# A change to a kernel

A Trainium2 kernel in raw Bass. Each change is traced through the code before it is run; then its result is given, and at the end why.

## The inputs

The reference program's inputs, by name, type and shape:

~~~text
x: float32 [4096, 512]
adj: float32 [4096, 4096]
L0_gnn_weight: float32 [512, 512]
L0_gnn_linear_i: float32 [1, 8, 64]
L0_gnn_linear_j: float32 [1, 8, 64]
L1_gnn_Wks: float32 [8, 512, 64]
L1_gnn_Wqs: float32 [8, 512, 64]
L1_gnn_Wvs: float32 [8, 512, 64]
L1_gnn_Wo: float32 [8, 64, 512]
~~~

## The kernel

This version passes the check below. Parts that the changes do not touch are left out, as marked.

~~~python
import math
from contextlib import ExitStack
import numpy as np
import concourse.bass as bass
from concourse import mybir
F32 = mybir.dt.float32
BF16 = mybir.dt.bfloat16
I32 = mybir.dt.int32
U16 = mybir.dt.uint16
F16 = mybir.dt.float16
F8 = mybir.dt.float8e4
U32 = mybir.dt.uint32
# ... lines 13 to 15 left out
ds = bass.ds
P = 128
N = 4096
D = 512
H = 8
F = D // H
KB = D // P
NT = N // P
CW = 512
C = N // CW
TC = CW // P
U = C * H
PIECES = N // CW
VG = 2 * F + 2
VA = 2 * F + 1
BIG = 2.0 ** 56
STEEP = 2.0 ** 60
VSCALE = 4096.0
PSHIFT = 8.0 * 25 * math.log(2.0)
# ... lines 35 to 40 stand in the diff
class Chain:
    def __init__(self, eng, sem):
        self.eng, self.sem, self.base, self.n = eng, sem, 0, 0
    def at(self, base):
        self.base, self.n = base, 0
    def __call__(self, ins):
        self.n += 1
        ins.then_inc(self.sem, 1)
        self.eng.wait_ge(self.sem, self.base + self.n)
def gate(eng, passed):
    eng.sem_inc(passed, 1)
class Space:
    def __init__(self, nc, ctx, tag):
        self.nc, self.ctx, self.tag = nc, ctx, tag
    def sb(self, name, shape, dt):
        return self.ctx.enter_context(self.nc.sbuf_tensor(f"{self.tag}_{name}", shape, dt))
    def ps(self, name, shape, dt):
        return self.ctx.enter_context(self.nc.psum_tensor(f"{self.tag}_{name}", shape, dt))
    def sem(self, name):
        return self.ctx.enter_context(self.nc.semaphore(f"{self.tag}_{name}"))
def make_constants(nc, k):
    with ExitStack() as ctx:
        s = Space(nc, ctx, "c")
        made = s.sem("made")
        block = ctx.enter_context(nc.Block())
        @block.gpsimd
        def _(pool):
            nc.gpsimd.memset(k.identf[:], 0.0).then_inc(made, 1)
            pool.wait_ge(made, 1)
            nc.gpsimd.affine_select(out=k.identf[:], in_=k.identf[:], compare_op=ALU.not_equal, fill=1.0, base=0,
                                    pattern=[[-1, P]], channel_multiplier=1).then_inc(made, 1)
        @block.vector
        def _(dve):
            dve.wait_ge(made, 2)
            hi = float(np.float16(8 * IDENTITY_BIAS))
            nc.vector.tensor_copy(k.identb[:], k.identf[:])
            nc.vector.tensor_copy(k.identh[:], k.identf[:])
            nc.vector.tensor_scalar(k.bias_hi[:], k.identf[:], hi, None, ALU.mult)
            nc.vector.tensor_scalar(k.bias_lo[:], k.identf[:], 8 * IDENTITY_BIAS - hi, None, ALU.mult)
            nc.vector.tensor_scalar(k.offdiag[:], k.identf[:], -1.0, 1.0, ALU.mult, ALU.add)
            nc.vector.tensor_scalar(k.edgediag[:], k.identf[:], EDGE, None, ALU.mult)
            nc.vector.memset(k.ones[:], 1.0)
            nc.vector.memset(k.minus_big[:], -BIG)
def project_gat(nc, k, x, weight, linear_i, linear_j, scr):
    with ExitStack() as ctx:
# ... lines 86 to 88 left out
        wl = s.sb("wl", [P, D], F32)
        w2 = s.sb("w2", [P, KB, 2 * H], F32)
        xs = s.sb("xs", [P, 2, TC, D], F32)
        xT = s.sb("xT", [P, 2, KB, CW], F32)
        wh = s.sb("wh", [P, NT, D], F32)
# ... lines 94 to 97 left out
        turned = s.ps("turned", [P, 2, D], F32)
# ... lines 99 to 102 left out
        folded, chain = s.sem("folded"), s.sem("chain")
        t_done, t_copied = s.sem("t_done"), s.sem("t_copied")
# ... lines 105 to 107 left out
        block = ctx.enter_context(nc.Block())
        x_c = x.rearrange("(n p) d -> p n d", p=P)
        @block.sync
        def _(sp):
            sp.dma_start(w[:], weight.rearrange("(k p) n -> p k n", p=P)).then_inc(loaded_w, 16)
            for n, lin_dram in enumerate((linear_i, linear_j)):
                sp.dma_start(lin[:, n, :], lin_dram.rearrange("a h f -> (a h f)").partition_broadcast(P)).then_inc(loaded_w, 16)
            sp.dma_start(xs[:, 0], x_c[:, 0:TC, :]).then_inc(loaded_x[0], 16)
            sp.dma_start(xs[:, 1], x_c[:, TC:2 * TC, :]).then_inc(loaded_x[1], 16)
            with sp.Fori(0, C // 2 - 1) as i:
                for b in range(2):
                    sp.wait_ge(t_done, TC * (2 * i + b + 1))
                    sp.dma_start(xs[:, b], x_c[:, ds((2 * i + b + 2) * TC, TC), :]).then_inc(loaded_x[b], 16)
            sp.wait_ge(aT_copied, C + 1)
            sp.dma_start(scr.a_i[:, :], aT[0:H, :]).then_inc(stored, 16)
            sp.wait_ge(topped, 2)
            sp.dma_start(scr.top_a[:, :], topT[:]).then_inc(stored, 16)
            sp.dma_start(scr.top_wh[:, :], top[:]).then_inc(stored, 16)
            sp.wait_ge(stored, 48)
# ... lines 127 to 188 left out
        def _(act):
            act.sem_inc(wh_copied, 3)
            with act.Fori(0, C // 2) as i:
                for b in range(2):
                    for t in range(TC):
                        n = TC * (2 * i + b) + t
                        act.wait_ge(wh_done, n + 1)
                        nc.scalar.copy(wh[:, ds(n, 1), :].rearrange("p a d -> p (a d)"), ps_wh[:, t % 2, :]).then_inc(wh_copied, 1)
                        nc.scalar.copy(aij[:, ds(n, 1), :].rearrange("p a d -> p (a d)"), ps_a[:, t % 2, 0:2 * H]).then_inc(wh_copied, 1)
            act.wait_ge(wh_copied, 2 * NT + 3)
            act.dma_start(scr.wh[:, :, :], wh[:]).then_inc(wh_stored, 16)
            act.wait_ge(wh_stored, 16)
def build_tables(nc, k, adj, scr):
    with ExitStack() as ctx:
        s = Space(nc, ctx, "b")
        tops = s.sb("tops", [P, P + 2 * H], F32)
        shift = s.sb("shift", [P, NT, H], F32)
# ... lines 206 to 212 left out
        wh = s.sb("wh", [P, 4, D], F32)
        prod = s.sb("prod", [P, 4, D], F32)
        tab = s.sb("tab", [P, 2, H, 2, VG], F16)
        loaded, chain, exped = s.sem("loaded"), s.sem("chain"), s.sem("exped")
        ready = s.sem("ready")
        ld = [s.sem(f"ld{i}") for i in range(2)]
        mult, high, low, stored = s.sem("mult"), s.sem("high"), s.sem("low"), [s.sem("stored0"), s.sem("stored1")]
        passed = s.sem("passed")
# ... lines 221 to 224 left out
        turned = s.ps("turned", [P, 2, TC, CW], BF16)
        adj_in = [s.sem(f"adj_in{i}") for i in range(4)]
        cast, masked, t_done, copied = (s.sem(n) for n in ("cast", "masked", "t_done", "copied"))
        row_out = [s.sem("row_out0"), s.sem("row_out1")]
        col_out = [s.sem("col_out0"), s.sem("col_out1")]
        block = ctx.enter_context(nc.Block())
# ... lines 231 to 283 left out
        def _(dve):
# ... lines 285 to 306 left out
            for i in range(0, NT // 2):
# ... lines 308 to 314 left out
                for b in range(2):
                    t = 2 * i + b
                    dve.wait_ge(ld[b], 16 * (i + 1))
                    for z in range(2):
                        nc.vector.tensor_tensor(prod[:, 2 * b + z, :].rearrange("p (h f) -> p h f", f=F),
                                                wh[:, b, :].rearrange("p (h f) -> p h f", f=F),
                                                vg[:, z, ds(t, 1), :].rearrange("p a h -> p h a").to_broadcast([P, H, F]),
                                                ALU.mult).then_inc(mult, 1)
                    for z in range(2):
                        dve.wait_ge(high, 2 * t + z + 1)
                        nc.vector.tensor_tensor(tab[:, b, :, z, F + 1:2 * F + 1], prod[:, 2 * b + z, :].rearrange("p (h f) -> p h f", f=F),
                                                tab[:, b, :, z, 0:F], ALU.subtract).then_inc(low, 1)
        @block.scalar
        def _(act):
            act.sem_inc(col_out[0], 16)
            act.sem_inc(col_out[1], 16)
            act.sem_inc(stored[0], 16)
            act.sem_inc(stored[1], 16)
            act.wait_ge(chain, 4)
            nc.scalar.activation(vf[:, 0], shift[:], ACT.Exp).then_inc(exped, 1)
            nc.scalar.activation(vf[:, 1], shift[:], ACT.Exp, scale=SLOPE).then_inc(exped, 1)
            act.wait_ge(chain, 9)
# ... lines 337 to 339 left out
            for i in range(0, NT // 2):
                for b in range(4):
                    g = 4 * i + b
                    act.wait_ge(t_done, g + 1 + 2)
                    act.wait_ge(col_out[b % 2], 16 * (2 * i + b // 2 + 1))
                    nc.scalar.copy(colm[:, b % 2], turned[:, b % 2], saturate=False).then_inc(copied, 1)
                for b in range(2):
                    t = 2 * i + b
                    act.wait_ge(stored[b], 16 * (i + 1))
                    for z in range(2):
                        nc.scalar.copy(tab[:, b, :, z, F:F + 1], vh[:, z, ds(t, 1), :].rearrange("p a h -> p h a"))
                        nc.scalar.copy(tab[:, b, :, z, 2 * F + 1:VG], vl[:, z, ds(t, 1), :].rearrange("p a h -> p h a"))
                        act.wait_ge(mult, 2 * t + z + 1)
                        nc.scalar.copy(tab[:, b, :, z, 0:F], prod[:, 2 * b + z, :].rearrange("p (h f) -> p h f", f=F)).then_inc(high, 1)
        @block.tensor
        def _(pe):
            pe.sem_inc(copied, 2)
            for i in range(0, G // 4):
                for b in range(4):
                    g = 4 * i + b
                    pe.wait_ge(cast, g + 1)
                    pe.wait_ge(copied, g + 1)
                    for jt in range(TC):
                        for it in range(TC):
# ... lines 364 to 370 stand in the diff
    with ExitStack() as ctx:
        s = Space(nc, ctx, "g")
        strip = s.sb("strip", [P, 2, NT, CW], F8)
        vals = s.sb("vals", [P, 2, NT, 2 * VG], F16)
        arow = s.sb("arow", [P, 2, CW], F32)
        step = s.sb("step", [P, RING, 4, CW], F8)
        pos = s.sb("pos", [P, RING, 4, CW], F8)
# ... lines 378 to 404 stand in the diff
            def load_half(h, b, half):
                tiles = slice(half * NT // 2, (half + 1) * NT // 2)
                sp.dma_start(vals[:, b, tiles], scr.gat_v[h, :, tiles, :]).then_inc(vals_in[half][b], 16)
# ... lines 408 to 417 left out
            for g in range(PIECES // 2, PIECES):
                load_piece(0, g)
# ... lines 420 to 426 stand in the diff
                    sp.wait_ge(neg_made, QUADS * u)
                    gate(sp, passed)
                    for g in range(PIECES):
                        load_piece(c + 1, g)
                if u + 2 < U:
                    sp.wait_ge(multiplied, QUADS * u + QUADS // 2)
                    load_half((h + 2) % H, b, 0)
                    sp.wait_ge(act_stepped, QUADS * (u + 1))
                    sp.wait_ge(own_stepped, QUADS * (u + 1))
# ... lines 436 to 444 stand in the diff
                u, j = n // QUADS, n % QUADS
                h, b = u % H, u % 2
                if j == 0:
                    act.wait_ge(rows_in[b], 16 * (u // 2 + 1))
                if n >= RING:
                    act.wait_ge(pos_made, n - RING + 1)
                for t in range(4):
                    if t != OWN:
                        ins = nc.scalar.activation(step[:, n % RING, t, :], arow[:, b, :], ACT.Sigmoid, scale=STEEP,
                                                   bias=k.steep[:, h, 4 * j + t:4 * j + t + 1], saturate=False)
                ins.then_inc(act_stepped, 1)
        @block.vector
        def _(dve):
# ... lines 458 to 460 left out
            def own_step(n):
# ... lines 462 to 467 left out
                nc.vector.tensor_scalar(step[:, n % RING, OWN, :], arow[:, b, :], k.a_j[:, 4 * j + OWN, h:h + 1], 0.0,
                                        ALU.add, ALU.is_gt, saturate=False).then_inc(own_stepped, 1)
            def positive(n):
# ... lines 471 to 476 left out
                if n >= RING:
                    dve.wait_ge(multiplied, n - RING + 1)
# ... lines 479 to 486 left out
            def evacuate(u):
                c, h, b = u // H, u % H, u % 2
                dve.wait_ge(multiplied, QUADS * (u + 1))
                nc.vector.tensor_tensor(scaled[:], acc[:, b, :, 0:2 * VG].rearrange("p q (z v) -> p q z v", z=2),
                                        k.row_factors[:, c * TC:(c + 1) * TC, h, :].unsqueeze(3).to_broadcast([P, TC, 2, VG]),
# ... lines 492 to 530 stand in the diff
                positive(n)
                if n + 1 < U * QUADS:
                    own_step(n + 1)
# ... lines 534 to 557 stand in the diff
                u, j = n // QUADS, n % QUADS
                b = u % 2
                if j == 0 and u >= 2:
                    pe.wait_ge(evac, u - 1)
                if j % (QUADS // 2) == 0:
                    pe.wait_ge(vals_in[j // (QUADS // 2)][b], 16 * (u // 2 + 1))
                pe.wait_ge(neg_made, n + 1)
                for t in range(4):
                    for it in range(TC):
                        rows = slice(it * P, (it + 1) * P)
                        for edges, lo, hi in ((pos, 0, VG), (neg, VG, 2 * VG)):
                            mm = pe.matmul(acc[:, b, it, lo:hi], edges[:, n % RING, t, rows], vals[:, b, 4 * j + t, lo:hi],
                                           start=j == 0 and t == 0 and lo == 0, stop=j == QUADS - 1 and t == 3, skip_group_check=True)
                mm.then_inc(multiplied, 1)
# ... lines 572 to 737 stand in the diff
    ROWS_B = F + 1
    VW = VA + F + 1
    EARLY = 28
    assert TILES == STEPS
    with ExitStack() as ctx:
        s = Space(nc, ctx, "m")
        kA = s.sb("kA", [P, KSLOTS, N], F16)
        kB = s.sb("kB", [P, SLOTS, N], F16)
        qA = s.sb("qA", [P, SLOTS, CW], F16)
        qB = s.sb("qB", [P, SLOTS, CW], F16)
        qC = s.sb("qC", [P, KSLOTS, CW], F16)
        v = s.sb("v", [P, SLOTS, NT, VA], F16)
        strip = s.sb("strip", [P, NT, CW], F8)
        rows = s.sb("rows", [P, TC, N], BF16)
# ... lines 752 to 758 left out
        num = s.sb("num", [P, TC, F], F32)
        den = s.sb("den", [P, TC, 1], F32)
        rden = s.sb("rden", [P, TC, 1], F32)
# ... lines 762 to 769 left out
        ones_in, strip_fixed, rows_fixed = s.sem("ones_in"), s.sem("strip_fixed"), s.sem("rows_fixed")
# ... lines 771 to 774 left out
        scored, exped, split, multiplied = s.sem("scored"), s.sem("exped"), s.sem("split"), s.sem("multiplied")
        copied, got_used, chain, o_ready = s.sem("copied"), s.sem("got_used"), s.sem("chain"), s.sem("o_ready")
        o_out, passed, passed_p, passed_v = (s.sem(n) for n in ("o_out", "passed", "passed_p", "passed_v"))
        block = ctx.enter_context(nc.Block())
# ... lines 779 to 782 left out
        def _(sp):
# ... lines 784 to 787 left out
            def load_keys(u):
                at, hf, tile, h = place(u)
# ... lines 790 to 1019 left out
            def divide(u):
                dve.wait_ge(got_used, u + 2)
                nc.vector.reciprocal(rden[:], den[:]).then_inc(inverted, 1)
                dve.wait_ge(inverted, u + 1)
                dve.wait_ge(o_out, 16 * (u + 1))
                nc.vector.tensor_tensor(o[:], num[:], rden[:].to_broadcast([P, TC, F]), ALU.mult).then_inc(o_ready, 1)
# ... lines 1026 to 1051 left out
def finish(nc, k, Wo, scr, out):
    with ExitStack() as ctx:
# ... lines 1054 to 1056 left out
        xs = s.sb("xs", [P, 2, TC, D], F32)
# ... lines 1058 to 1060 left out
        bn = s.sb("bn", [P, TC, 6], F32)
        mv = s.sb("mv", [P, TC, 2], F32)
        root = s.sb("root", [P, TC], F32)
        rstd = s.sb("rstd", [P, TC], F32)
        tmp = s.sb("tmp", [P, TC], F32)
        turned = s.ps("turned", [P, 2, D], F32)
        ps_y = s.ps("ps_y", [P, 2, D], F32)
        w_in, c_in = s.sem("w_in"), [s.sem("c_in0"), s.sem("c_in1")]
        t_done, t_copied, y_done, y_added = s.sem("t_done"), s.sem("t_copied"), s.sem("y_done"), s.sem("y_added")
        chain, var_ready, rooted, normed = s.sem("chain"), s.sem("var_ready"), s.sem("rooted"), s.sem("normed")
        z_out, passed, passed_v = [s.sem("z_out0"), s.sem("z_out1")], s.sem("passed"), s.sem("passed_v")
        block = ctx.enter_context(nc.Block())
        o_v = scr.o.rearrange("(n p) d -> p n d", p=P)
        x1_v = scr.x1.rearrange("(n p) d -> p n d", p=P)
# ... lines 1075 to 1077 left out
            def load(c, b):
                sp.dma_start(os_[:, b], o_v[:, ds(c * TC, TC), :]).then_inc(c_in[b], 16)
                sp.dma_start(xs[:, b], x1_v[:, ds(c * TC, TC), :]).then_inc(c_in[b], 16)
# ... lines 1081 to 1122 left out
        def _(dve):
# ... lines 1124 to 1127 left out
            with dve.Fori(0, C // 2) as i:
                for b in range(2):
# ... lines 1130 to 1132 left out
                    for t in range(TC):
# ... lines 1134 to 1137 left out
                        ins = nc.vector.bn_stats(bn[:, t, :], y[:, b, t, :])
                    link(ins)
                    gate(dve, passed_v)
                    for t in range(TC):
                        ins = nc.vector.bn_aggr(mv[:, t, :], bn[:, t, :])
# ... lines 1143 to 1151 left out
                    for t in range(TC):
                        ins = nc.vector.tensor_scalar(z[:, b, t, :], y[:, b, t, :], mv[:, t, 0:1], rstd[:, t:t + 1],
                                                      ALU.subtract, ALU.mult)
                    ins.then_inc(normed, 1)
        @block.scalar
        def _(act):
            def turn(c, t):
                act.wait_ge(t_done, TC * c + t + 1)
                nc.scalar.copy(oT[:, t % 2], turned[:, t % 2, :].rearrange("p (k n) -> p k n", k=KB)).then_inc(t_copied, 1)
            def take_root(c):
                act.wait_ge(var_ready, c + 1)
                nc.scalar.activation(root[:], tmp[:], ACT.Sqrt).then_inc(rooted, 1)
            for t in range(TC):
                turn(0, t)
            with act.Fori(1, C) as c:
                turn(c, 0)
                take_root(c - 1)
                for t in range(1, TC):
                    turn(c, t)
            take_root(C - 1)
class Kept:
    pass
def build(nc, x, adj, weight, linear_i, linear_j, Wks, Wqs, Wvs, Wo, out):
    k, scr = Kept(), Kept()
    with ExitStack() as ctx:
# ... lines 1177 to 1179 left out
        k.identf = s.sb("identf", [P, P], F32)
        k.identb = s.sb("identb", [P, P], BF16)
        k.identh = s.sb("identh", [P, P], F16)
        k.bias_hi = s.sb("bias_hi", [P, P], F16)
        k.bias_lo = s.sb("bias_lo", [P, P], F16)
        k.offdiag = s.sb("offdiag", [P, P], BF16)
        k.ones = s.sb("ones", [P, P], F32)
        k.mean_wh = s.sb("mean_wh", [P, D], F32)
        k.a_i = s.sb("a_i", [P, NT, H], F32)
        k.a_j = s.sb("a_j", [P, NT, H], F32)
        k.steep = s.sb("steep", [P, H, NT], F32)
        k.minus_big = s.sb("minus_big", [P, 1], F32)
# ... lines 1192 to 1198 stand in the diff
        scr.wh = dram("wh", (P, NT, D), F32)
        scr.gat_v = dram("gat_v", (H, P, NT, 2 * VG), F16)
        scr.row_mask = dram("row_mask", (N, N), BF16)
        scr.edge_T = dram("edge_T", (N, N), F8)
        scr.y = dram("y", (N, D), F32)
        scr.x1 = dram("x1", (N, D), F32)
        scr.q_hi = dram("q_hi", (D, N), F16)
        scr.q_lo = dram("q_lo", (D, N), F16)
        scr.k_hi = dram("k_hi", (D, 2 * N), F16)
        scr.k_lo = dram("k_lo", (D, 2 * N), F16)
        scr.v = dram("v", (H, P, 2 * NT, VA), F16)
        scr.offset = dram("offset", (U, CW), F16)
        scr.o = dram("o", (N, D), F32)
# ... lines 1212 to 1219 stand in the diff
def kernel(**inputs):
    import concourse.bacc as _bacc
    from concourse.bass_utils import run_bass_kernel_spmd as _run
# ... lines 1223 to 1228 left out
    args.append(nc.dram_tensor("out_0", (N, D), F32, kind="ExternalOutput").ap())
    build(nc, *args)
    return _run(nc, [arrays], core_ids=[0]).results[0]["out_0"]
~~~

## The check

Each version is built for the chip and then run in the instruction-level simulator with its race detector on. The run must end, and the outputs must be finite and agree with the reference within bounds. A version can fail by a data race, a semaphore race, a deadlock, NaN or inf, wrong values, a read of memory that it has not written, or a refusal by the build. The simulator fills memory that was never written with NaN and refuses most reads of bytes that still belong to an earlier tile.

## Change 1, to the kernel above

~~~diff
--- before.py
+++ after.py
@@ -35,6 +35,7 @@
 HALVE = 2.0 ** -5
 UPPER = 2.0 ** 16
 EDGE = 2.0 ** -6
+WSCALE = 2.0 ** 6
 SLOPE = 0.2
 EPS = 1e-5
 IDENTITY_BIAS = 0.01
@@ -364,7 +365,7 @@
                             mm = pe.transpose(turned[:, b % 2, jt, it * P:(it + 1) * P],
                                               none[:, b % 2, it, jt * P:(jt + 1) * P], k.identb[:])
                     mm.then_inc(t_done, 1)
-def gat(nc, k, x, scr):
+def gat(nc, k, scr):
     QUADS = NT // 4
     RING = 4
     OWN = 3
@@ -378,27 +379,16 @@
         neg = s.sb("neg", [P, RING, 4, CW], F8)
         scaled = s.sb("scaled", [P, TC, 2, VG], F32)
         part = s.sb("part", [P, TC, 2, F + 1], F32)
-        num = s.sb("num", [P, TC, H, F], F32)
-        den = s.sb("den", [P, TC, H], F32)
-        lone = s.sb("lone", [P, TC, H], F32)
-        rden = s.sb("rden", [P, TC, H], F32)
-        xs = s.sb("xs", [P, TC, D], F32)
-        y = s.sb("y", [P, TC, D], F32)
-        y2 = s.sb("y2", [P, TC, D], F32)
-        bn = s.sb("bn", [P, TC, 6], F32)
-        mv = s.sb("mv", [P, TC, 2], F32)
+        num = s.sb("num", [P, 2, TC, H, F], F32)
         acc = s.ps("acc", [P, 2, TC, 512], F32)
         vals_in = [[s.sem(f"vals_in{half}{b}") for b in range(2)] for half in range(2)]
         rows_in = [s.sem("rows_in0"), s.sem("rows_in1")]
         strip_in = [[s.sem(f"strip_in{b}{g}") for g in range(PIECES // 4)] for b in range(2)]
-        x_in, multiplied = s.sem("x_in"), s.sem("multiplied")
+        multiplied = s.sem("multiplied")
         act_stepped, own_stepped, pos_made, neg_made = (s.sem(n) for n in ("act_stepped", "own_stepped", "pos_made", "neg_made"))
-        chain, evac, den_ready = s.sem("chain"), s.sem("evac"), s.sem("den_ready")
-        y_ready, y_normed, y_out, x_used = s.sem("y_ready"), s.sem("y_normed"), s.sem("y_out"), s.sem("x_used")
-        passed, passed_v = s.sem("passed"), s.sem("passed_v")
+        chain, evac, num_ready, num_out, passed = (s.sem(n) for n in ("chain", "evac", "num_ready", "num_out", "passed"))
         block = ctx.enter_context(nc.Block())
         strip_v = scr.edge_T.rearrange("(g t p) i -> p g t i", p=P, g=PIECES)
-        x_v = x.rearrange("(n p) d -> p n d", p=P)
         y_v = scr.y.rearrange("(n p) d -> p n d", p=P)
         @block.sync
         def _(sp):
@@ -420,7 +410,6 @@
             load_rows(0, 1, 1)
             for half in range(2):
                 load_half(1, 1, half)
-            sp.dma_start(xs[:], x_v[:, 0:TC, :]).then_inc(x_in, 16)
             for u in range(U):
                 c, h, b = u // H, u % H, u % 2
                 if h == 0 and c + 1 < C:
@@ -436,9 +425,6 @@
                     load_rows((u + 2) // H, (h + 2) % H, b)
                     sp.wait_ge(multiplied, QUADS * (u + 1))
                     load_half((h + 2) % H, b, 1)
-                if h == 1 and c > 0:
-                    sp.wait_ge(x_used, c)
-                    sp.dma_start(xs[:], x_v[:, c * TC:(c + 1) * TC, :]).then_inc(x_in, 16)
         @block.scalar
         def _(act):
             for n in range(U * QUADS):
@@ -492,39 +478,12 @@
                                         ALU.mult).then_inc(evac, 1)
                 dve.wait_ge(evac, u + 1)
                 link(nc.vector.tensor_tensor(part[:], scaled[:, :, :, 0:F + 1], scaled[:, :, :, F + 1:VG], ALU.add))
-                link(nc.vector.tensor_tensor(num[:, :, h, :], part[:, :, 0, 0:F], part[:, :, 1, 0:F], ALU.add))
-                link(nc.vector.tensor_tensor(den[:, :, h:h + 1], part[:, :, 0, F:F + 1], part[:, :, 1, F:F + 1], ALU.add))
-            def end_chunk(c):
-                link(nc.vector.tensor_scalar(lone[:], den[:], 0.0, None, ALU.is_equal))
-                link(nc.vector.tensor_tensor(den[:], den[:], lone[:], ALU.add))
-                link(nc.vector.reciprocal(den[:], den[:]))
-                nc.vector.tensor_scalar(rden[:], den[:], k.top_wh[:, 0:1], None, ALU.mult).then_inc(den_ready, 1)
-            def divide(c):
-                dve.wait_ge(den_ready, c + 1)
-                link(nc.vector.tensor_tensor(y[:].rearrange("p t (h f) -> p (t h) f", f=F), num[:].rearrange("p t h f -> p (t h) f"),
-                                             rden[:].rearrange("p t h -> p (t h)").unsqueeze(2).to_broadcast([P, TC * H, F]), ALU.mult))
-            def alone(c):
-                if c > 0:
-                    dve.wait_ge(y_out, 16 * c)
-                for t in range(TC):
-                    ins = nc.vector.tensor_tensor(y2[:, t, :].rearrange("p (h f) -> p h f", f=F),
-                                                  lone[:, t, :].unsqueeze(2).to_broadcast([P, H, F]),
-                                                  k.mean_wh[:].rearrange("p (h f) -> p h f", f=F), ALU.mult)
-                link(ins)
-            def residual(c):
-                link(nc.vector.tensor_tensor(y[:], y[:], y2[:], ALU.add))
-                dve.wait_ge(x_in, 16 * (c + 1))
-                nc.vector.tensor_tensor(y2[:], y[:], xs[:], ALU.add).then_inc(y_ready, 1)
-            def norm_chunk(c):
-                dve.wait_ge(y_ready, c + 1)
-                for t in range(TC):
-                    ins = nc.vector.bn_stats(bn[:, t, :], y2[:, t, :])
-                link(ins)
-                gate(dve, passed_v)
-                for t in range(TC):
-                    ins = nc.vector.bn_aggr(mv[:, t, :], bn[:, t, :])
-                link(ins)
-                nc.vector.tensor_copy(k.stats[:, c * TC:(c + 1) * TC, :], mv[:]).then_inc(y_normed, 1)
+                if h == 0 and c >= 2:
+                    dve.wait_ge(num_out, 16 * (c - 1))
+                link(nc.vector.tensor_tensor(num[:, c % 2, :, h, :], part[:, :, 0, 0:F], part[:, :, 1, 0:F], ALU.add))
+                if h == H - 1:
+                    dve.sem_inc(num_ready, 1)
+                nc.vector.tensor_tensor(k.den[:, c * TC:(c + 1) * TC, h:h + 1], part[:, :, 0, F:F + 1], part[:, :, 1, F:F + 1], ALU.add)
             own_step(0)
             for n in range(U * QUADS):
                 u, j = n // QUADS, n % QUADS
@@ -534,24 +493,7 @@
                 negative(n)
                 if j == 2 and u > 0:
                     evacuate(u - 1)
-                if u % H == 0 and u > 0:
-                    c = u // H - 1
-                    if j == 2:
-                        end_chunk(c)
-                    if j == 3:
-                        divide(c)
-                    if j == 4:
-                        alone(c)
-                    if j == 5:
-                        residual(c)
-                    if j == 6:
-                        norm_chunk(c)
             evacuate(U - 1)
-            end_chunk(C - 1)
-            divide(C - 1)
-            alone(C - 1)
-            residual(C - 1)
-            norm_chunk(C - 1)
         @block.tensor
         def _(pe):
             for n in range(U * QUADS):
@@ -572,166 +514,254 @@
         @block.gpsimd
         def _(pool):
             for c in range(C):
-                pool.wait_ge(y_ready, c + 1)
-                pool.sem_inc(x_used, 1)
-                pool.dma_start(y_v[:, c * TC:(c + 1) * TC, :], y2[:]).then_inc(y_out, 16)
-            pool.wait_ge(y_out, 16 * C)
-def project_heads(nc, k, Wks, Wqs, Wvs, scr):
+                pool.wait_ge(num_ready, c + 1)
+                pool.dma_start(y_v[:, c * TC:(c + 1) * TC, :], num[:, c % 2].rearrange("p t h f -> p t (h f)")).then_inc(num_out, 16)
+            pool.wait_ge(num_out, 16 * C)
+def project_heads(nc, k, x, Wks, Wqs, Wvs, scr):
+    GROUPS = 2 * KB + TC
     with ExitStack() as ctx:
         s = Space(nc, ctx, "p")
-        wq = s.sb("wq", [P, KB, H, F], F32)
-        wk = s.sb("wk", [P, KB, H, F], F32)
-        wv = s.sb("wv", [P, KB, H, F], F32)
-        ys = s.sb("ys", [P, 2, TC, D], F32)
-        xT = s.sb("xT", [P, KB, CW], F32)
+        w = s.sb("w", [P, 3, KB, H, F], F32)
+        wh = s.sb("wh", [P, 3, KB, H, F], F16)
+        wl = s.sb("wl", [P, 3, KB, H, F], F16)
+        nums = s.sb("nums", [P, 2, TC, D], F32)
+        xs = s.sb("xs", [P, 2, TC, D], F32)
+        y = s.sb("y", [P, TC, D], F32)
+        y2 = s.sb("y2", [P, TC, D], F32)
         x1 = s.sb("x1", [P, 2, TC, D], F32)
-        root = s.sb("root", [P, NT], F32)
-        rstd = s.sb("rstd", [P, NT], F32)
-        tmp = s.sb("tmp", [P, NT], F32)
-        shift = s.sb("shift", [P, NT], F32)
+        xTh = s.sb("xTh", [P, 2, KB, CW], F16)
+        xTl = s.sb("xTl", [P, 2, KB, CW], F16)
+        lone = s.sb("lone", [P, TC, H], F32)
+        rden = s.sb("rden", [P, TC, H], F32)
+        bn = s.sb("bn", [P, TC, 6], F32)
+        mv = s.sb("mv", [P, TC, 2], F32)
+        root = s.sb("root", [P, TC], F32)
+        rstd = s.sb("rstd", [P, TC], F32)
+        tmp = s.sb("tmp", [P, TC], F32)
         hi = s.sb("hi", [P, 4, CW], F16)
         lo = s.sb("lo", [P, 4, CW], F16)
         vv = s.sb("vv", [P, 2, H, TC, VA], F16)
         turned = s.ps("turned", [P, 2, D], F32)
         ps = s.ps("ps", [P, 4, CW], F32)
-        w_in, y_in = s.sem("w_in"), [s.sem("y_in0"), s.sem("y_in1")]
-        chain, rooted, normed, t_done, t_copied = s.sem("chain"), s.sem("rooted"), s.sem("normed"), s.sem("t_done"), s.sem("t_copied")
-        done, high, low, ones_in, passed = (s.sem(n) for n in ("done", "high", "low", "ones_in", "passed"))
+        w_in = [s.sem(f"w_in{n}") for n in range(3)]
+        y_in = [s.sem("y_in0"), s.sem("y_in1")]
+        w_high, w_low, ones_in, summed = (s.sem(n) for n in ("w_high", "w_low", "ones_in", "summed"))
+        chain, var_ready, rooted, normed = s.sem("chain"), s.sem("var_ready"), s.sem("rooted"), s.sem("normed")
+        t_done, t_high, t_low = s.sem("t_done"), s.sem("t_high"), s.sem("t_low")
+        done, high, low, passed = (s.sem(n) for n in ("done", "high", "low", "passed"))
         out = [s.sem(f"out{b}") for b in range(4)]
         v_out = [s.sem("v_out0"), s.sem("v_out1")]
         x_out = [s.sem("x_out0"), s.sem("x_out1")]
         block = ctx.enter_context(nc.Block())
         y_v = scr.y.rearrange("(n p) d -> p n d", p=P)
+        x_v = x.rearrange("(n p) d -> p n d", p=P)
         x1_v = scr.x1.rearrange("(n p) d -> p n d", p=P)
-        GROUPS = 2 * KB + TC
         @block.sync
         def _(sp):
-            sp.dma_start(ys[:, 0], y_v[:, 0:TC, :]).then_inc(y_in[0], 16)
-            for w, src in ((wq, Wqs), (wk, Wks), (wv, Wvs)):
-                for kb in range(KB):
-                    sp.dma_start(w[:, kb], src[:, kb * P:(kb + 1) * P, :].rearrange("h p f -> p h f")).then_inc(w_in, 16)
-            sp.dma_start(ys[:, 1], y_v[:, TC:2 * TC, :]).then_inc(y_in[1], 16)
-            def chunk(i, b, more):
-                c = 2 * i + b
+            def load(c):
+                tiles = slice(c * TC, (c + 1) * TC)
+                sp.dma_start(nums[:, c % 2], y_v[:, tiles, :]).then_inc(y_in[c % 2], 16)
+                sp.dma_start(xs[:, c % 2], x_v[:, tiles, :]).then_inc(y_in[c % 2], 16)
+            def store_x1(c):
                 sp.wait_ge(normed, TC * (c + 1))
                 gate(sp, passed)
-                sp.dma_start(x1_v[:, ds(c * TC, TC), :], x1[:, b]).then_inc(x_out[b], 16)
-                if more:
-                    sp.dma_start(ys[:, b], y_v[:, ds((c + 2) * TC, TC), :]).then_inc(y_in[b], 16)
+                sp.dma_start(x1_v[:, c * TC:(c + 1) * TC, :], x1[:, c % 2]).then_inc(x_out[c % 2], 16)
+            load(0)
+            for n, src in enumerate((Wqs, Wks, Wvs)):
+                for kb in range(KB):
+                    sp.dma_start(w[:, n, kb], src[:, kb * P:(kb + 1) * P, :].rearrange("h p f -> p h f")).then_inc(w_in[n], 16)
+            load(1)
+            store_x1(0)
+            for c in range(C):
+                if c + 2 < C:
+                    sp.wait_ge(summed, c + 1)
+                    gate(sp, passed)
+                    load(c + 2)
                 for g in range(2 * KB):
-                    sp.wait_ge(low, 4 + GROUPS * c + g + 1)
+                    sp.wait_ge(low, GROUPS * c + g + 1)
                     gate(sp, passed)
                     rows = slice((g % KB) * P, (g % KB + 1) * P)
                     if g < KB:
-                        sp.dma_start(scr.q_hi[rows, ds(c * CW, CW)], hi[:, g % 4, :]).then_inc(out[g % 4], 16)
-                        sp.dma_start(scr.q_lo[rows, ds(c * CW, CW)], lo[:, g % 4, :]).then_inc(out[g % 4], 16)
+                        sp.dma_start(scr.q_hi[rows, c * CW:(c + 1) * CW], hi[:, g % 4, :]).then_inc(out[g % 4], 16)
+                        sp.dma_start(scr.q_lo[rows, c * CW:(c + 1) * CW], lo[:, g % 4, :]).then_inc(out[g % 4], 16)
                     else:
-                        for twice in range(2):
-                            sp.dma_start(scr.k_hi[rows, ds(c * CW + twice * N, CW)], hi[:, g % 4, :]).then_inc(out[g % 4], 16)
-                            sp.dma_start(scr.k_lo[rows, ds(c * CW + twice * N, CW)], lo[:, g % 4, :]).then_inc(out[g % 4], 16)
-                sp.wait_ge(low, 4 + GROUPS * (c + 1))
+                        for at in (c * CW, c * CW + N):
+                            sp.dma_start(scr.k_hi[rows, at:at + CW], hi[:, g % 4, :]).then_inc(out[g % 4], 16)
+                            sp.dma_start(scr.k_lo[rows, at:at + CW], lo[:, g % 4, :]).then_inc(out[g % 4], 16)
+                if c + 1 < C:
+                    store_x1(c + 1)
+                sp.wait_ge(low, GROUPS * (c + 1))
                 gate(sp, passed)
-                for twice in range(2):
-                    sp.dma_start(scr.v[:, :, ds(c * TC + twice * NT, TC), :].rearrange("h p t v -> p h (t v)"),
-                                 vv[:, b].rearrange("p h t v -> p h (t v)")).then_inc(v_out[b], 16)
-            with sp.Fori(0, C // 2 - 1) as i:
-                for b in range(2):
-                    chunk(i, b, True)
+                for at in (c * TC, c * TC + NT):
+                    sp.dma_start(scr.v[:, :, at:at + TC, :].rearrange("h p t v -> p h (t v)"),
+                                 vv[:, c % 2].rearrange("p h t v -> p h (t v)")).then_inc(v_out[c % 2], 16)
             for b in range(2):
-                chunk(C // 2 - 1, b, False)
-            for b in range(2):
-                sp.wait_ge(x_out[b], 16 * (C // 2 + 1))
-                sp.wait_ge(v_out[b], 32 * (C // 2 + 1))
+                sp.wait_ge(x_out[b], 16 * C // 2)
+                sp.wait_ge(v_out[b], 32 * C // 2)
             for b in range(4):
-                sp.wait_ge(out[b], 96 * C + 64)
+                sp.wait_ge(out[b], 96 * C)
         @block.vector
         def _(dve):
             link = Chain(dve, chain)
-            link(nc.vector.tensor_scalar(tmp[:], k.stats[:, :, 1], EPS, None, ALU.add))
-            dve.wait_ge(rooted, 1)
-            link(nc.vector.reciprocal(rstd[:], root[:]))
-            link(nc.vector.tensor_tensor(root[:], rstd[:], rstd[:], ALU.mult))
-            link(nc.vector.tensor_tensor(root[:], root[:], tmp[:], ALU.mult))
-            link(nc.vector.tensor_scalar(root[:], root[:], -0.5, 1.5, ALU.mult, ALU.add))
-            link(nc.vector.tensor_tensor(rstd[:], rstd[:], root[:], ALU.mult))
-            link(nc.vector.memset(vv[:], 1.0))
-            dve.sem_inc(ones_in, 1)
-            for b in range(2):
-                dve.sem_inc(x_out[b], 16)
-            with dve.Fori(0, C // 2) as i:
-                for b in range(2):
-                    c = 2 * i + b
-                    dve.wait_ge(y_in[b], 16 * (i + 1))
-                    dve.wait_ge(x_out[b], 16 * (i + 1))
+            def lower_weight(n):
+                dve.wait_ge(w_high, n + 1)
+                nc.vector.scalar_tensor_tensor(out=wl[:, n].rearrange("p k h f -> p (k h f)"), in0=w[:, n].rearrange("p k h f -> p (k h f)"),
+                                               scalar=WSCALE, in1=wh[:, n].rearrange("p k h f -> p (k h f)"),
+                                               op0=ALU.mult, op1=ALU.subtract).then_inc(w_low, 1)
+            def prepare(c, part):
+                b = c % 2
+                if part == 0:
+                    den = k.den[:, c * TC:(c + 1) * TC, :]
+                    link(nc.vector.tensor_scalar(lone[:], den, 0.0, None, ALU.is_equal))
+                    link(nc.vector.tensor_tensor(rden[:], den, lone[:], ALU.add))
+                    link(nc.vector.reciprocal(rden[:], rden[:]))
+                    link(nc.vector.tensor_scalar(rden[:], rden[:], k.top_wh[:, 0:1], None, ALU.mult))
+                    dve.wait_ge(y_in[b], 32 * (c // 2 + 1))
+                    link(nc.vector.tensor_tensor(y[:].rearrange("p t (h f) -> p (t h) f", f=F),
+                                                 nums[:, b].rearrange("p t (h f) -> p (t h) f", f=F),
+                                                 rden[:].rearrange("p t h -> p (t h)").unsqueeze(2).to_broadcast([P, TC * H, F]), ALU.mult))
+                if part == 1:
                     for t in range(TC):
-                        nc.vector.tensor_scalar(x1[:, b, t, :], ys[:, b, t, :], k.stats[:, ds(c * TC + t, 1), 0:1].rearrange("p a s -> p (a s)"),
-                                                rstd[:, ds(c * TC + t, 1)], ALU.subtract, ALU.mult).then_inc(normed, 1)
-                    dve.wait_ge(done, GROUPS * c + 1)
+                        ins = nc.vector.tensor_tensor(y2[:, t, :].rearrange("p (h f) -> p h f", f=F),
+                                                      lone[:, t, :].unsqueeze(2).to_broadcast([P, H, F]),
+                                                      k.mean_wh[:].rearrange("p (h f) -> p h f", f=F), ALU.mult)
+                    link(ins)
+                if part == 2:
+                    link(nc.vector.tensor_tensor(y[:], y[:], y2[:], ALU.add))
+                if part == 3:
+                    nc.vector.tensor_tensor(y[:], y[:], xs[:, b], ALU.add).then_inc(summed, 1)
+                if part == 4:
+                    dve.wait_ge(summed, c + 1)
                     for t in range(TC):
-                        dve.wait_ge(t_done, TC * c + t + 1)
-                        nc.vector.tensor_copy(xT[:, :, t * P:(t + 1) * P],
-                                              turned[:, t % 2, :].rearrange("p (k n) -> p k n", k=KB)).then_inc(t_copied, 1)
-                    for g in range(GROUPS):
-                        dve.wait_ge(high, GROUPS * c + g + 1)
-                        if g < 2 * KB:
-                            nc.vector.tensor_tensor(lo[:, g % 4, :], ps[:, g % 4, :], hi[:, g % 4, :], ALU.subtract).then_inc(low, 1)
+                        ins = nc.vector.bn_stats(bn[:, t, :], y[:, t, :])
+                    link(ins)
+                if part == 5:
+                    for t in range(TC):
+                        ins = nc.vector.bn_aggr(mv[:, t, :], bn[:, t, :])
+                    link(ins)
+                    nc.vector.tensor_scalar(tmp[:], mv[:, :, 1], EPS, None, ALU.add).then_inc(var_ready, 1)
+                if part == 6:
+                    dve.wait_ge(rooted, c + 1)
+                    link(nc.vector.reciprocal(rstd[:], root[:]))
+                    link(nc.vector.tensor_tensor(root[:], rstd[:], rstd[:], ALU.mult))
+                    link(nc.vector.tensor_tensor(root[:], root[:], tmp[:], ALU.mult))
+                    link(nc.vector.tensor_scalar(root[:], root[:], -0.5, 1.5, ALU.mult, ALU.add))
+                    link(nc.vector.tensor_tensor(rstd[:], rstd[:], root[:], ALU.mult))
+                if part == 7:
+                    if c >= 2:
+                        dve.wait_ge(x_out[b], 16 * (c // 2))
+                        dve.wait_ge(t_done, TC * (c - 1))
+                    for t in range(TC):
+                        nc.vector.tensor_scalar(x1[:, b, t, :], y[:, t, :], mv[:, t, 0:1], rstd[:, t:t + 1],
+                                                ALU.subtract, ALU.mult).then_inc(normed, 1)
+            def lower_x(c, t):
+                dve.wait_ge(t_high, TC * c + t + 1)
+                nc.vector.tensor_tensor(xTl[:, c % 2, :, t * P:(t + 1) * P], turned[:, t % 2, :].rearrange("p (k n) -> p k n", k=KB),
+                                        xTh[:, c % 2, :, t * P:(t + 1) * P], ALU.subtract).then_inc(t_low, 1)
+            def lower(c, g):
+                dve.wait_ge(high, GROUPS * c + g + 1)
+                if g < 2 * KB:
+                    nc.vector.scalar_tensor_tensor(out=lo[:, g % 4, :], in0=ps[:, g % 4, :], scalar=1.0 / WSCALE, in1=hi[:, g % 4, :],
+                                                   op0=ALU.mult, op1=ALU.subtract).then_inc(low, 1)
+                else:
+                    t = g - 2 * KB
+                    nc.vector.scalar_tensor_tensor(out=vv[:, c % 2, :, t, 0:F], in0=ps[:, g % 4, :].rearrange("p (h f) -> p h f", f=F),
+                                                   scalar=1.0 / WSCALE, in1=vv[:, c % 2, :, t, F:2 * F],
+                                                   op0=ALU.mult, op1=ALU.subtract).then_inc(low, 1)
+            for part in range(6):
+                prepare(0, part)
+            lower_weight(0)
+            prepare(0, 6)
+            prepare(0, 7)
+            nc.vector.memset(vv[:], 1.0).then_inc(ones_in, 1)
+            for t in range(TC):
+                lower_x(0, t)
+            lower_weight(1)
+            lower_weight(2)
+            for c in range(C):
+                for g in range(GROUPS):
+                    lower(c, g)
+                    if c + 1 < C:
+                        if g < 8:
+                            prepare(c + 1, g)
+                        if g == 9 or g == 10:
+                            lower_x(c + 1, 2 * (g - 9))
+                            lower_x(c + 1, 2 * (g - 9) + 1)
+        @block.tensor
+        def _(pe):
+            def turn(c, t):
+                pe.wait_ge(normed, TC * c + t + 1)
+                if TC * c + t >= 2:
+                    pe.wait_ge(t_low, TC * c + t - 1)
+                for kb in range(KB):
+                    mm = pe.transpose(turned[:, t % 2, kb * P:(kb + 1) * P], x1[:, c % 2, t, kb * P:(kb + 1) * P], k.identf[:])
+                mm.then_inc(t_done, 1)
+            def group(c, g):
+                b, n = c % 2, g // KB
+                if c == 0 and g % KB == 0:
+                    pe.wait_ge(w_low, n + 1)
+                if g == 0:
+                    pe.wait_ge(t_low, TC * (c + 1))
+                if GROUPS * c + g >= 4:
+                    pe.wait_ge(low, GROUPS * c + g - 3)
+                for kb in range(KB):
+                    for at, (wx, xx) in enumerate(((wh, xTh), (wl, xTh), (wh, xTl))):
+                        first, last = kb == 0 and at == 0, kb == KB - 1 and at == 2
+                        if n < 2:
+                            fb = g % KB
+                            mm = pe.matmul(ps[:, g % 4, :], wx[:, n, kb, 2 * fb:2 * fb + 2, :].rearrange("p h f -> p (h f)"), xx[:, b, kb, :],
+                                           start=first, stop=last)
                         else:
                             t = g - 2 * KB
-                            nc.vector.tensor_tensor(vv[:, b, :, t, 0:F], ps[:, g % 4, :].rearrange("p (h f) -> p h f", f=F),
-                                                    vv[:, b, :, t, F:2 * F], ALU.subtract).then_inc(low, 1)
-        @block.tensor
-        def _(pe):
-            pe.sem_inc(low, 4)
-            pe.sem_inc(done, 1)
-            pe.sem_inc(t_copied, 2)
-            pe.wait_ge(w_in, 16 * 3 * KB)
-            with pe.Fori(0, C // 2) as i:
-                for b in range(2):
-                    c = 2 * i + b
-                    for t in range(TC):
-                        pe.wait_ge(normed, TC * c + t + 1)
-                        pe.wait_ge(t_copied, TC * c + t + 1)
-                        for kb in range(KB):
-                            mm = pe.transpose(turned[:, t % 2, kb * P:(kb + 1) * P], x1[:, b, t, kb * P:(kb + 1) * P], k.identf[:])
-                        mm.then_inc(t_done, 1)
-                    pe.wait_ge(t_copied, TC * (c + 1) + 2)
-                    for g in range(GROUPS):
-                        pe.wait_ge(low, GROUPS * c + g + 1)
-                        for kb in range(KB):
-                            if g < 2 * KB:
-                                w, fb = (wq, wk)[g // KB], g % KB
-                                mm = pe.matmul(ps[:, g % 4, :], w[:, kb, 2 * fb:2 * fb + 2, :].rearrange("p h f -> p (h f)"), xT[:, kb, :],
-                                               start=kb == 0, stop=kb == KB - 1)
-                            else:
-                                t = g - 2 * KB
-                                mm = pe.matmul(ps[:, g % 4, :], xT[:, kb, t * P:(t + 1) * P], wv[:, kb].rearrange("p h f -> p (h f)"),
-                                               start=kb == 0, stop=kb == KB - 1)
-                        mm.then_inc(done, 1)
+                            mm = pe.matmul(ps[:, g % 4, :], xx[:, b, kb, t * P:(t + 1) * P], wx[:, n, kb].rearrange("p h f -> p (h f)"),
+                                           start=first, stop=last)
+                mm.then_inc(done, 1)
+            for t in range(TC):
+                turn(0, t)
+            for c in range(C):
+                for g in range(GROUPS):
+                    group(c, g)
+                    if c + 1 < C and (g == 9 or g == 10):
+                        turn(c + 1, 2 * (g - 9))
+                        turn(c + 1, 2 * (g - 9) + 1)
         @block.scalar
         def _(act):
-            act.wait_ge(chain, 1)
-            nc.scalar.activation(root[:], tmp[:], ACT.Sqrt).then_inc(rooted, 1)
-            for b in range(2):
-                act.sem_inc(v_out[b], 32)
-            for b in range(4):
-                act.sem_inc(out[b], 64)
+            def raise_x(c, t):
+                act.wait_ge(t_done, TC * c + t + 1)
+                nc.scalar.copy(xTh[:, c % 2, :, t * P:(t + 1) * P], turned[:, t % 2, :].rearrange("p (k n) -> p k n", k=KB)).then_inc(t_high, 1)
+            def take_root(c):
+                act.wait_ge(var_ready, c + 1)
+                nc.scalar.activation(root[:], tmp[:], ACT.Sqrt).then_inc(rooted, 1)
+            def raise_out(c, g):
+                act.wait_ge(done, GROUPS * c + g + 1)
+                if g < 2 * KB:
+                    if c > 0 or g >= KB:
+                        act.wait_ge(out[g % 4], 96 * c + 32 * (g // KB))
+                    nc.scalar.activation(hi[:, g % 4, :], ps[:, g % 4, :], ACT.Copy, scale=1.0 / WSCALE).then_inc(high, 1)
+                else:
+                    t = g - 2 * KB
+                    if t == 0 and c >= 2:
+                        act.wait_ge(v_out[c % 2], 32 * (c // 2))
+                    nc.scalar.activation(vv[:, c % 2, :, t, F:2 * F], ps[:, g % 4, :].rearrange("p (h f) -> p h f", f=F), ACT.Copy,
+                                         scale=1.0 / WSCALE).then_inc(high, 1)
+            for n in range(3):
+                act.wait_ge(w_in[n], 16 * KB)
+                nc.scalar.activation(wh[:, n].rearrange("p k h f -> p (k h f)"), w[:, n].rearrange("p k h f -> p (k h f)"), ACT.Copy,
+                                     scale=WSCALE).then_inc(w_high, 1)
+                if n == 0:
+                    take_root(0)
+            for t in range(TC):
+                raise_x(0, t)
             act.wait_ge(ones_in, 1)
-            with act.Fori(0, C // 2) as i:
-                for b in range(2):
-                    c = 2 * i + b
-                    for g in range(GROUPS):
-                        act.wait_ge(done, GROUPS * c + g + 2)
-                        if g < KB:
-                            act.wait_ge(out[g % 4], 96 * c + 64)
-                            nc.scalar.copy(hi[:, g % 4, :], ps[:, g % 4, :]).then_inc(high, 1)
-                        elif g < 2 * KB:
-                            act.wait_ge(out[g % 4], 96 * c + 64 + 32)
-                            nc.scalar.copy(hi[:, g % 4, :], ps[:, g % 4, :]).then_inc(high, 1)
-                        else:
-                            t = g - 2 * KB
-                            if t == 0:
-                                act.wait_ge(v_out[b], 32 * (i + 1))
-                            nc.scalar.copy(vv[:, b, :, t, F:2 * F], ps[:, g % 4, :].rearrange("p (h f) -> p h f", f=F)).then_inc(high, 1)
+            for c in range(C):
+                for g in range(GROUPS):
+                    raise_out(c, g)
+                    if c + 1 < C:
+                        if g == 5:
+                            take_root(c + 1)
+                        if g == 9 or g == 10:
+                            raise_x(c + 1, 2 * (g - 9))
+                            raise_x(c + 1, 2 * (g - 9) + 1)
 def attend(nc, k, scr):
     WIDE = 2 * CW
     STEPS, ERING, SLOTS, KSLOTS, TILES, LAG = NT // 2, 4, 3, 4, TC * N // WIDE, 3
@@ -1192,7 +1222,7 @@
         k.edgediag = s.sb("edgediag", [P, P], BF16)
         k.row_factors = s.sb("row_factors", [P, NT, H, 2], F32)
         k.top_wh = s.sb("top_wh", [P, 1], F32)
-        k.stats = s.sb("stats", [P, NT, 2], F32)
+        k.den = s.sb("den", [P, NT, H], F32)
         scr.a_i = dram("a_i", (H, N), F32)
         scr.top_a = dram("top_a", (2 * H, 1), F32)
         scr.top_wh = dram("top_wh", (P, 1), F32)
@@ -1212,8 +1242,8 @@
         make_constants(nc, k)
         project_gat(nc, k, x, weight, linear_i, linear_j, scr)
         build_tables(nc, k, adj, scr)
-        gat(nc, k, x, scr)
-        project_heads(nc, k, Wks, Wqs, Wvs, scr)
+        gat(nc, k, scr)
+        project_heads(nc, k, x, Wks, Wqs, Wvs, scr)
         attend(nc, k, scr)
         finish(nc, k, Wo, scr, out)
 _INS = ["x", "adj", "L0_gnn_weight", "L0_gnn_linear_i", "L0_gnn_linear_j", "L1_gnn_Wks", "L1_gnn_Wqs", "L1_gnn_Wvs", "L1_gnn_Wo"]
~~~

### Trace

1. The diff in order.
- WSCALE = 64 is added.
- `gat` loses x, xs, y, y2, lone, rden and bn/mv. `num` becomes [P, 2, TC, H, F]. Semaphores x_in, den_ready, y_ready, y_normed, y_out, x_used and passed_v go; num_ready and num_out arrive.
- The sync queue in `gat` loses its x loads.
- `evacuate` writes num[:, c % 2] and k.den; the end-of-chunk normalisation is removed.
- The gpsimd queue stores num[:, c % 2] to scr.y.
- `project_heads` takes over division, lone rows, residual and norm, and does three fp16 matmuls per kb with wh, wl, xTh, xTl. Its loops are unrolled, with 12 groups per chunk over four PSUM banks.
- k.stats becomes k.den, and the call sites change.

2. Removed waits in `gat`. y_out 16*c guarded the single y2 buffer. At chunk c it demanded every store issued so far (0..c-1), so no increment beyond the target could be pending. The replacement is `if h == 0 and c >= 2: dve.wait_ge(num_out, 16 * (c - 1))`. This one demands c-1 stores.

3. num_ready. The last head's num write goes through `link`, which waits on chain; then `dve.sem_inc(num_ready, 1)`. Earlier heads were linked too. The value is c+1 after chunk c, and the store reads only completed bytes. That direction is ordered by the chain wait.

4. num_out by hand. Store 0 (slot 0) is issued after evacuate(7), store 1 (slot 1) after evacuate(15). At evacuate(16), c=2, h=0, the Vector queue waits num_out >= 16 before writing slot 0. Can store 1 be in flight then? Num_ready reached 2 at evacuate(15), one unit earlier, so gpsimd may already have issued it. Does anything make store 1 begin after store 0 has landed? The gpsimd loop is `pool.wait_ge(num_ready, c + 1)` followed by the DMA, with no wait on num_out until the last line. The Vector queue has no num_out wait for c = 0 or 1. Nothing does.

5. Would queue order supply it? The Trainium skill's DMA page says two DMAs through the same engine or queue are not ordered in completion, and that with two in flight on one semaphore the wait can pass through the later one's early increments. Here, for instance, store 0 could have 15 increments and store 1 one: the count is 16 while part of num slot 0 is still to be read. The following write to num[:, 0] would then also overlap a DMA read.

6. Middle trip c=4: the wait is 48 for stores 0..2. Store 3 is issued after num_ready 4, from evacuate(31), before evacuate(32). Store 2's completion is not demanded by any earlier wait, since chunk 3's wait was 32. The same ambiguity holds. c=7: the wait is 96 with store 6 pending beside store 5. The final 16*8=128 counts all stores and is unambiguous.

7. k.den's add carries no increment. `part` is rewritten in the next evacuation, far later on the same Vector queue and after waits on later Vector instructions such as evac. k.den is read only in the next function's block. The exact handling at block exit is not printed; the adjacent functions rely on it for scr tensors too. No fault is established there.

8. `project_heads` loads. y_in[b] gets 32 per chunk, and the wait is 32*(c//2+1). load(c+2) follows summed c+1, which is after y_in was waited for, so per-slot counts are clean. load(2) waits summed 1; the last load is load(7), from c=5.

9. x1 and stores. Part 7 for c>=2 waits x_out[b] 16*(c//2) and t_done TC*(c-1). At c=2 these are 16 and 4: store 0 and all four turns of chunk 0. Both close the reuse. out[g%4] gains 32 for q and 64 for k per chunk; the waits are 96c and 96c+32. At c=1, g=0 that is 96, everything issued so far on that slot. v_out[b] waits 32*(c//2), also complete.

10. PSUM. `turned` bank t%2 waits t_low n-1 for turn n, so turn 2 waits for lower_x 0. lower_x follows t_high, so Scalar and Vector reads of the bank do not overlap. ps bank g%4: group index G>=4 waits low G-3, that is, group G-4 lowered. xTh/xTl slot reuse for chunk c+1 comes after group (c,9), beyond all groups of c-1.

11. Cycle test. PE runs group 9, turns 0 and 1, group 10, turns 2 and 3. Turn 2 needs lower_x 0, issued after lower(c,9), which needs only high of group 9. take_root(c+1) after raise_out(c,5) waits var_ready from prepare part 5, after lower(c,5). Part 6 comes after lower(c,6), with rooted already possible. At the start, lower_weight(0) waits w_high 1, and Scalar then takes the root. lower_x(0) waits t_high, which comes after all three weights are raised. No cycle appears.

12. Values and first writes. wh = 64w, wl = 64w - wh, and the products are scaled by 1/64. The three-term sum drops only low times low. vv is memset before ones_in, and Scalar waits ones_in before writing its columns. rden, lone and y2 are written before they are read. scalar_tensor_tensor has one PSUM input and one SBUF input, which is legal.

13. Space. Bytes per partition: w 24576, wh+wl 24576, nums+xs 32768, y+y2 16384, x1 16384, xTh+xTl 16384, hi+lo 8192, vv 16512. That is about 152 KiB plus small and kept tiles, well under 208 KiB.

14. Weighing. The only fault found is the double-buffered num with a single num_out: from c=2, two unordered stores can both feed the wait at 16. In `project_heads` the stores have a semaphore per slot (x_out, v_out, out). The possible overwrite of num is a consequence of the ambiguous wait, so a detector should name the semaphore first. Its risk is that the simulator may treat same-queue DMAs as ordered. The forecast is a semaphore race on num_out in `gat`.

Verdict before the run: it fails with a semaphore race (chance of passing: 14 in 100).

### Result

The version failed with a semaphore race.

~~~text
SemaphoreRace: DVE (I-7454) waits for semaphore $158 g_num_out >= 16, which can be met by Pool (I-28003) (incremented it to 16) and also by Pool (I-28005) (incremented it to 32): on hardware the wait may pass after either.
~~~

## Trying a fix

Steps 4 and 5 found this fault. In the message, the Vector wait g_num_out >= 16 is evacuate(16)'s; Pool I-28003 and I-28005 are stores 0 and 1. Each `num` slot needs its own count; a Pool wait between stores would also serve, but would serialise the two slots.

~~~diff
--- before.py
+++ after.py
@@ -387,5 +387,6 @@
         multiplied = s.sem("multiplied")
         act_stepped, own_stepped, pos_made, neg_made = (s.sem(n) for n in ("act_stepped", "own_stepped", "pos_made", "neg_made"))
-        chain, evac, num_ready, num_out, passed = (s.sem(n) for n in ("chain", "evac", "num_ready", "num_out", "passed"))
+        chain, evac, num_ready, passed = (s.sem(n) for n in ("chain", "evac", "num_ready", "passed"))
+        num_out = [s.sem("num_out0"), s.sem("num_out1")]
         block = ctx.enter_context(nc.Block())
         strip_v = scr.edge_T.rearrange("(g t p) i -> p g t i", p=P, g=PIECES)
@@ -480,5 +481,5 @@
                 link(nc.vector.tensor_tensor(part[:], scaled[:, :, :, 0:F + 1], scaled[:, :, :, F + 1:VG], ALU.add))
                 if h == 0 and c >= 2:
-                    dve.wait_ge(num_out, 16 * (c - 1))
+                    dve.wait_ge(num_out[c % 2], 16 * (c // 2))
                 link(nc.vector.tensor_tensor(num[:, c % 2, :, h, :], part[:, :, 0, 0:F], part[:, :, 1, 0:F], ALU.add))
                 if h == H - 1:
@@ -516,6 +517,7 @@
             for c in range(C):
                 pool.wait_ge(num_ready, c + 1)
-                pool.dma_start(y_v[:, c * TC:(c + 1) * TC, :], num[:, c % 2].rearrange("p t h f -> p t (h f)")).then_inc(num_out, 16)
-            pool.wait_ge(num_out, 16 * C)
+                pool.dma_start(y_v[:, c * TC:(c + 1) * TC, :], num[:, c % 2].rearrange("p t h f -> p t (h f)")).then_inc(num_out[c % 2], 16)
+            for b in range(2):
+                pool.wait_ge(num_out[b], 16 * C // 2)
 def project_heads(nc, k, x, Wks, Wqs, Wvs, scr):
     GROUPS = 2 * KB + TC
~~~

Before chunk c reuses its slot, exactly c // 2 stores have been issued on that slot's semaphore, and the next is issued only after the wait, through `num_ready`. So 16 * (c // 2) counts them all, and each final count is 64. One more semaphore is used and no SBUF. The remaining risk is a fault in the rewritten `project_heads` that this race hid; its per-slot counts and its queue order hold on a recount, so a pass is likely. Chance of passing: 85 in 100.

The patched version passed the check.

The pass confirms the per-slot counts: the patch cures the race instead of quieting the message, and it also covers the later waits of 32, 48, 64, 80 and 96. It gives up no overlap between the two slots and no part of the change, and costs one more semaphore. The three edits were tested only together, and the patched version was not run on a chip. No other printed place shows the same slip.

## Why change 1 failed

The rule comes from the message and from the Trainium skill's DMA page: with two DMAs in flight on one semaphore, the later one's early increments can fill the count. Among such DMA increments, an uncounted one is safe only when ordered after the wait or after the counted ones.

Before the change, store c of `y2` needed `y_ready` c + 1, which came after the wait for 16 * c. On a chip `num[:, 0]` could be overwritten while store 0 still reads it, which would corrupt `scr.y`; not run.

The trace in hindsight. The forecast was right. Step 4 decided it, by finding no wait between stores 0 and 1 while the Vector wait asks for 16; step 5 gave the rule. Both hold. The result settles the doubt in step 14 for this wait: being on the same queue does not make the increments of stores 0 and 1 count as ordered. Step 7 left the order of `k.den` at block exit on unprinted handling, and the patched version keeps those lines and passes. Step 6's later waits of 48 and 96 have the same flaw, though the message names only the first. Step 12 is too broad where it gives `scalar_tensor_tensor` one PSUM and one SBUF input: in `lower_weight` both tensor inputs, `w` and `wh`, are in SBUF. That had no part in this failure.

To carry over. When one buffer becomes two slots and its stores may overlap, check each wait on a shared DMA semaphore: if increments beyond the awaited count are ordered neither after the wait nor after the counted ones, the wait does not prove that the older store has landed. Give each slot its own semaphore, or order the later store after the wait or after the older store's completion.
